# A change to a kernel

A Trainium2 kernel in raw Bass. Each change is traced through the code before it is run; then its result is given, and at the end why.

## The inputs

The reference program's inputs, by name, type and shape:

~~~text
x: float32 [16, 112, 256]
ctx_1024: float32 [16, 375, 256]
mask_Bx1xSxS2_if1: int32 [16, 1, 112, 375]
L0_attn_Wq: float32 [256, 256]
L0_attn_bq: float32 [256]
L0_attn_Wk: float32 [256, 256]
L0_attn_bk: float32 [256]
L0_attn_Wv: float32 [256, 256]
L0_attn_bv: float32 [256]
L0_attn_Wo: float32 [256, 256]
L0_xattn_Wq: float32 [256, 256]
L0_xattn_bq: float32 [256]
L0_xattn_Wk: float32 [256, 256]
L0_xattn_bk: float32 [256]
L0_xattn_Wv: float32 [256, 256]
L0_xattn_bv: float32 [256]
L0_xattn_Wo: float32 [256, 256]
L0_xattn_bo: float32 [256]
L0_ffn_gate_w: float32 [1024, 256]
L0_ffn_up_w: float32 [1024, 256]
L0_ffn_down_w: float32 [256, 1024]
L0_ffn_s_in: float32 [1]
L0_ffn_s_in_down: float32 [1]
~~~

## The kernel

This version passes the check below. Parts that the changes do not touch are left out, as marked.

~~~python
from contextlib import ExitStack
import concourse.bass as bass
from concourse import mybir
FP32, BF16, I32 = mybir.dt.float32, mybir.dt.bfloat16, mybir.dt.int32
RMAX = bass.bass_isa.ReduceOp.max
ALU, ACT, AX = mybir.AluOpType, mybir.ActivationFunctionType, mybir.AxisListType
B, TOK, D = 16, 112, 256
H, DH = 16, 16
KEYS = 375
NKC, KP = 3, 125
FF = 1024
P = 128
NE = D // P
# ... lines 14 to 38 left out
def wait(eng, sem, value):
    if isinstance(value, int) and value <= 0:
        return
    eng.wait_ge(sem, value)
def decoder_layer(nc, x, ctx_in, mask, a_wq, a_bq, a_wk, a_bk, a_wv, a_bv, a_wo,
                  c_wq, c_bq, c_wk, c_bk, c_wv, c_bv, c_wo, c_bo,
                  w_gate, w_up, w_down, s_in, s_in_down, out):
    with ExitStack() as stack:
# ... lines 47 to 53 left out
        xsx = keep("xsx", [TOK, B, D + 2])
        xs, mv = xsx[:, :, 0:D], xsx[:, :, D:D + 2]
# ... lines 56 to 65 left out
        identf = sb("identf", [P, P])
        own2 = sb("own2", [P, 2])
        cq, ck, cv, cwo = (sb(n, [P, NE, D]) for n in ("cq", "ck", "cv", "cwo"))
        cbq, cbk = (sb(n, [P, NE]) for n in ("cbq", "cbk"))
        cbv, cbo = sb("cbv", [KP, D]), sb("cbo", [TOK, D])
        ctx_sb = sb("ctx_sb", [KP, 2, NKC, D])
        mask_sb = sb("mask_sb", [TOK, 2, KEYS], I32)
        def two_heads(ap):
            return ap.rearrange("p (n s d) -> p n s d", s=2, d=DH)
# ... lines 75 to 80 left out
        HC = 2 * FF
        HBK, XBK = HC // BLK, 2 * D // BLK
        xn = sb("xn", [TOK, 2, D])
        xnT = sb("xnT", [P, 2, NE, TOK])
        qz = sb("qz", [P, 2, NE, 2, TOK])
        qT = sb("qT", [P, 2, NE, TOK])
        kT = sb("kT", [P, 2, NE, KEYS])
# ... lines 88 to 93 left out
        rden = sb("rden", [P, NKC, TOK])
        ctxT = sb("ctxT", [P, 2, NE, KEYS])
        gone = sb("gone", [TOK, NKC, KP], BF16)
        even, stays = sb("even", [KP, 2, NKC, TOK]), sb("stays", [KP, 2, NKC, TOK])
        flat = sb("flat", [KP, 2, NKC, D])
        plus_one = sb("plus_one", [KP, 1])
        ones, bv_parts = sb("ones", [P, KP], BF16), sb("bv_parts", [P, D], BF16)
        bv_rest, bv_part = sb("bv_rest", [KP, D]), sb("bv_part", [KP, D], BF16)
        g6, rg = sb("g6", [P, 2]), sb("rg", [P, 2])
        g6_x = sb("g6_x", [P, XBK])
        rg_x = sb("rg_x", [P, XBK])
        x_half = sb("x_half", [P, NT])
        scores = attention.enter_context(nc.psum_tensor("scores", [P, 4, 512], FP32))
        wide = attention.enter_context(nc.psum_tensor("wide", [P, 2, 512], FP32))
        small = attention.enter_context(nc.psum_tensor("small", [P, 512], FP32))
        head_out = attention.enter_context(nc.psum_tensor("head_out", [P, 512], FP32))
        one = ExitStack()
        def sa(name, shape, dt=FP32):
            return one.enter_context(nc.sbuf_tensor("a_" + name, shape, dt))
        raw = sa("raw", [P, 4, NE, D])
        wqT, wkT, wvT, woT = (sa(n, [P, NE, D]) for n in ("wqT", "wkT", "wvT", "woT"))
        raw_w = sa("raw_w", [P, 3, 2 * FF])
        abq, abk, abv = (sa(n, [P, NE]) for n in ("bq", "bk", "bv"))
        bv_cols, bv_row = sa("bv_cols", [P, NE, TOK]), sa("bv_row", [TOK, D])
        bq_own = sa("bq_own", [P, 2, NE])
# ... lines 119 to 126 stand in the diff
        wmax, gmax, glob, g6w, rgw = (sa(n, [P, 3]) for n in ("wmax", "gmax", "glob", "g6w", "rgw"))
        WC = FF
        WBK = WC // BLK
        w_amax = sa("w_amax", [P, 3, 2 * WBK])
        w_sc, w_su, w_dq, w_inv = (sa("w_" + n, [P, WBK]) for n in ("sc", "su", "dq", "inv"))
        w_sm, w_sc8 = sa("w_sm", [P, WBK], BF16), sa("w_sc8", [P, 2, WBK], BF16)
        w_t, w_mag, w_r = sa("w_t", [P, WC]), sa("w_mag", [P, WC], BF16), sa("w_r", [P, WC], BF16)
# ... lines 134 to 143 stand in the diff
        ld_b, ld_c, ld_g, ld_v = sem("ld_b"), sem("ld_c"), sem("ld_g"), sem("ld_v")
# ... lines 145 to 150 stand in the diff
        def rows_of(t):
            return 0 if t == 1 else t - LAG
        def weight_bank(n):
            return s_ps[:, n] if n < 3 else ho_ps[:]
        def weight_part(t, w, i):
            n, half = i // 2, i % 2
            return t[:, n, half * WC:(half + 1) * WC]
        def in_blocks(ap):
            return ap.rearrange("p (n s) -> p n s", s=BLK)
        def over_blocks(ap):
            return ap.unsqueeze(2).to_broadcast([P, WBK, BLK])
        xt = sb("xt", [P, NT, D])
        x_stat, x_mv = sb("x_stat", [P, NT, 6]), sb("x_mv", [P, NT, 2])
        x_varp, x_rstd, x_shift_t = (sb(n, [P, NT]) for n in ("x_varp", "x_rstd", "x_sh"))
        x_unit, x_t = sb("x_unit", [P, 2 * D]), sb("x_t", [P, 2 * D])
        x_mag, x_r = sb("x_mag", [P, 2 * D], BF16), sb("x_r", [P, 2 * D], BF16)
        x_amax, x_sc, x_su, x_dq, x_inv = (sb("x_" + n, [P, XBK]) for n in ("amax", "sc", "su", "dq", "inv"))
        x_sm, x_sc8 = sb("x_sm", [P, XBK], BF16), sb("x_sc8", [P, 2, XBK], BF16)
        qx = sb("qx", [P, NT, D], BF16)
        gateT, upT = sb("gateT", [P, NE, FF], BF16), sb("upT", [P, NE, FF], BF16)
        downT = sb("downT", [P, FF // P, D], BF16)
        unit = sb("unit", [P, 2, HC])
        unit_t = work[:, 0:HC]
        mag = work[:, HC:HC + HC // 2].bitcast(BF16)
# ... lines 175 to 179 left out
        ores = sb("ores", [P, 2, 2, D])
# ... lines 181 to 184 left out
        def xT_ps(p):
            return wide[:, 0 if p < 2 else 1].bitcast(BF16)[:, 0:2 * D].rearrange("p (a c t) -> p a c t", a=2, c=NE)
# ... lines 187 to 189 left out
        y_last = (scores[:, 2, 0:D], head_out[:, 0:D])
        last_T_ps = (wide[:, 1], scores[:, 3])
        HALF_T = FF // P // 2
        gone_T = head_out[0:KP, D:].bitcast(BF16)[:, 0:NKC * TOK]
# ... lines 194 to 209 left out
        def pair_values(rows, r, kc, h):
            return v[0:rows, r, kc, h // 2, h % 2:h % 2 + 2, :].rearrange("p s d -> p (s d)")
# ... lines 212 to 237 left out
        s = {n: sem("c_" + n) for n in (
            "xn", "biased", "gone", "gone_ps", "gone_read", "flat", "xnT_ps", "small_read", "q_ps", "qz",
            "ctxT_ps", "wide_read", "k_ps", "v_ps", "s_ps", "max", "sm_ps", "exp", "rden", "prob",
# ... lines 241 to 246 left out
        with nc.Block() as block:
            @block.sync
            def _(sp):
# ... lines 250 to 258 left out
                for n, w in enumerate((w_gate, w_up)):
                    sp.dma_start(raw_w[:, n].rearrange("p (n e) -> p n e", e=D),
# ... lines 261 to 265 left out
                sp.dma_start(cbo[:], c_bo.unsqueeze(0).to_broadcast([TOK, D])).then_inc(ld_c, 16)
                with nc.allow_non_contiguous_dma(reason="biases, one value per partition"):
                    for dst, bias in ((cbq, c_bq), (cbk, c_bk)):
                        sp.dma_start(dst[:], bias.rearrange("(a p) -> p a", p=P)).then_inc(ld_c, 16)
# ... lines 270 to 273 left out
                for n in range(B + 2):
# ... lines 275 to 279 left out
                    if n >= 2:
                        sp.wait_ge(s["x2"], n - 1)
                        for b, row, tile, off, rows in pieces():
                            if b == n - 2:
                                sp.dma_start(xt[off:off + rows, tile, :], xs[row:row + rows, b, :]
                                             ).then_inc(x_in[tile // 2], 16)
                rows = out.rearrange("b t d -> (b t) d").rearrange("(n p) d -> p n d", p=P)
                for p in range(NPT - 1):
                    sp.wait_ge(s["out"], p + 1)
                    sp.dma_start(rows[:, 2 * p:2 * p + 2, :], ores[:, p % 2]).then_inc(stored[p % 2], 16)
                for a in range(2):
                    sp.wait_ge(s["out"], NPT + a)
                    sp.dma_start(rows[:, NT - 2 + a, :], ores[:, (NPT - 1) % 2, a]).then_inc(stored[(NPT - 1) % 2], 16)
# ... lines 293 to 295 left out
            def _(pool):
                pool.memset(identf[:], 0.0).then_inc(a_s["link_p"], 1)
                pool.memset(identb[:], 0.0).then_inc(a_s["link_p"], 1)
                pool.memset(own2[:], SCALE).then_inc(a_s["link_p"], 1)
                pool.wait_ge(a_s["link_p"], 3)
                for m in (identf, identb):
# ... lines 302 to 310 left out
                for n in range(4):
                    rows = own2[32 * n:32 * n + 32]
                    chain(pool.affine_select(out=rows, in_=rows, compare_op=ALU.is_ge, fill=0.0, base=0,
                                             pattern=[[-DH, 2]], channel_multiplier=1))
                    chain(pool.affine_select(out=rows, in_=rows, compare_op=ALU.is_ge, fill=0.0, base=DH - 1,
                                             pattern=[[DH, 2]], channel_multiplier=-1))
                pool.sem_inc(a_s["rows"], 1)
# ... lines 318 to 323 left out
                pool.wait_ge(a_s["bv_row"], 1)
# ... lines 325 to 336 left out
                def own_queries(q):
                    b, r, _ = q
                    wait(pool, s["s_ps"], 3 * b - 3)
                    wait(pool, s["small_read"], 2 * b + 2)
                    pool.tensor_tensor(qz[:, r], qT[:, r].unsqueeze(2).to_broadcast([P, NE, 2, TOK]),
                                       own2[:].unsqueeze(1).unsqueeze(3).to_broadcast([P, NE, 2, TOK]),
                                       ALU.mult).then_inc(s["qz"], 1)
                def output_bias(q):
                    b, r, _ = q
                    pool.wait_ge(s["xn"], b + 1)
                    pool.tensor_tensor(xs[:, b, :], xs[:, b, :], cbo[:], ALU.add).then_inc(s["biased"], 1)
# ... lines 348 to 392 left out
                for t in range(B + LAG + 1):
                    if t < B:
                        pool.wait_ge(a_s["xn"], t + 1)
                        pool.tensor_tensor(xs[:, t, :], xs[:, t, :], bv_row[:], ALU.add).then_inc(a_s["biased"], 1)
# ... lines 397 to 453 left out
            def _(dve):
# ... lines 455 to 458 left out
                dve.memset(a_v[:, :, :, 1, :], 0.0)
# ... lines 460 to 510 left out
                dve.wait_ge(a_s["rows"], 1)
                for n in range(2):
                    dve.tensor_scalar(bq_own[:, n], abq[:], own2[:, n:n + 1], None, ALU.mult)
                dve.tensor_scalar(bv_cols[:], abv[:].unsqueeze(2).to_broadcast([P, NE, TOK]), 1.0, None, ALU.mult
                                  ).then_inc(a_s["bv_cols"], 1)
                def row_max(b, u):
                    dve.wait_ge(a_s["s1_ps"], b + 1)
                    wait(dve, a_s["mT_ps"], b)
                    dve.tensor_reduce(mpad[:].rearrange("p g (j r) -> p j g r", r=32)[:, 2 * u:2 * u + 2, :, 2],
                                      s_ps[0:TOK, 2 * u:2 * u + 2, 0:4 * TOK].rearrange("p j (g k) -> p j g k", g=4),
# ... lines 521 to 527 left out
                def a_residual(b):
                    dve.wait_ge(a_s["y_ps"], b + 1)
                    dve.wait_ge(a_s["biased"], b + 1)
# ... lines 531 to 593 left out
                def key_max(q, kc):
                    b, r, _ = q
                    wait(dve, s["s_ps"], 3 * b + kc + 1)
# ... lines 597 to 614 left out
                def residual(q):
                    b, r, _ = q
                    wait(dve, s["y_ps"], b + 1)
                    wait(dve, s["biased"], b + 1)
                    dve.tensor_tensor(xs[:, b, :], small[0:TOK, 0:D], xs[:, b, :], ALU.add).then_inc(s["x2"], 1)
# ... lines 620 to 699 left out
                def rounded(p, with_x):
                    first, second = slice(0, FF), slice(FF, HC)
                    dve.wait_ge(s["mag"], 2 * p + 1)
                    link(dve.scalar_tensor_tensor(out=unit_t[:, first], in0=mag[:, first], scalar=FP4_SHIFT,
                                                  in1=unit_t[:, first], op0=ALU.max, op1=ALU.add))
# ... lines 705 to 709 left out
                    link(dve.scalar_tensor_tensor(out=r16[:, first], in0=mag[:, first], scalar=FP4_SHIFT, in1=unit_t[:, first],
# ... lines 711 to 715 left out
                def rounded_last():
                    p = NPT - 1
                    first, second = slice(0, FF), slice(FF, HC)
                    dve.wait_ge(s["inv"], p + 1)
                    dve.wait_ge(s["hT_ps"], 2 * p - 2)
                    for a, c in enumerate((first, second)):
# ... lines 722 to 724 left out
                    link(dve.scalar_tensor_tensor(out=unit_t[:, first], in0=mag[:, first], scalar=FP4_SHIFT,
                                                  in1=unit_t[:, first], op0=ALU.max, op1=ALU.add))
# ... lines 727 to 729 left out
                    link(dve.scalar_tensor_tensor(out=r16[:, first], in0=mag[:, first], scalar=FP4_SHIFT, in1=unit_t[:, first],
# ... lines 731 to 775 left out
                for n in range(B):
                    new, now, old, older = (in_turn(n + i) for i in (1, 0, -1, -2))
                    first, second = pair_begun(n), pair_begun(n - 1)
# ... lines 779 to 804 left out
                    if n == B - 1:
                        x_statistics(first)
                        x_variance(first)
# ... lines 808 to 814 left out
                    if first is not None and n < B - 1:
                        x_statistics(first)
                        x_variance(first)
# ... lines 818 to 856 left out
            def _(act):
                act.dma_start(raw[:, 1], whole(a_wk)).then_inc(ld_w[1], 16)
                with nc.allow_non_contiguous_dma(reason="biases, one value per partition"):
                    for dst, bias in ((abq, a_bq), (abk, a_bk), (abv, a_bv)):
                        act.dma_start(dst[:], bias.rearrange("(a p) -> p a", p=P)).then_inc(ld_b, 16)
                act.dma_start(raw[:, 3], whole(a_wo)).then_inc(ld_w[3], 16)
                act.dma_start(cbv[:], c_bv.unsqueeze(0).to_broadcast([KP, D])).then_inc(ld_v, 16)
                for n, g in enumerate((s_in, s_in_down)):
                    act.dma_start(gs[:, n:n + 1], g.unsqueeze(0).to_broadcast([P, 1])).then_inc(ld_g, 16)
                def a_normal(b):
                    act.wait_ge(a_s["shift"], b // XG + 1)
                    wait(act, a_s["xnT_ps"], b - 1)
                    act.activation(a_xn[:, b % 2], xs[:, b, :], ACT.Identity, bias=mv[:, b, 0:1],
                                   scale=rstd[:, b, 0:1]).then_inc(a_s["xn"], 1)
                def weight_copy(n, dst):
                    act.wait_ge(a_s["w_ps"], n + 1)
                    act.copy(dst[:].rearrange("p a b -> p (a b)"), weight_bank(n)).then_inc(a_s["w_sb"], 1)
# ... lines 874 to 880 left out
                def normal(b):
                    act.wait_ge(a_s["shift2"], b // XG + 1)
                    wait(act, s["xnT_ps"], b - 1)
                    act.activation(xn[:, b % 2], xs[:, b, :], ACT.Identity, bias=mv[:, b, 0:1],
                                   scale=rstd[:, b, 0:1]).then_inc(s["xn"], 1)
                def input_copy(q):
                    b, r, _ = q
                    wait(act, s["xnT_ps"], b + 1)
                    wait(act, s["q_ps"], b - 1)
                    act.copy(xnT[:, r].rearrange("p a t -> p (a t)"), inputs(b)[:, 0:NE * TOK]).then_inc(s["small_read"], 1)
                def context_copy(q):
                    b, r, _ = q
                    wait(act, s["ctxT_ps"], b + 1)
                    wait(act, s["v_ps"], b - 1)
                    act.copy(ctxT[:, r], wide[:, :, 0:KEYS]).then_inc(s["wide_read"], 1)
                def values(q):
                    b, r, _ = q
                    wait(act, s["v_ps"], b + 1)
                    wait(act, s["pv"], 3 * b - 3)
                    act.copy(v[0:KP, r, :, :, 0:3:2, :].rearrange("p k n s d -> p (k n) s d"),
                             wide[0:KP].rearrange("p a b -> p (a b)")[:, 0:NKC * D].rearrange("p (n s d) -> p n s d", s=2, d=DH)
                             ).then_inc(s["wide_read"], 1)
                def flat_values(q):
                    b, r, _ = q
                    wait(act, s["wide_read"], values_read(b))
                    act.copy(flat[:, r].rearrange("p k (n s d) -> p (k n) s d", s=2, d=DH),
                             v[0:KP, r, :, :, 0:3:2, :].rearrange("p k n s d -> p (k n) s d")).then_inc(s["flat"], 1)
                def queries(q):
                    b, r, _ = q
                    wait(act, s["q_ps"], b + 1)
                    wait(act, s["qz"], b - 1)
                    for m in range(NE):
                        last = act.activation(qT[:, r, m], inputs(b)[:, m * TOK:(m + 1) * TOK],
                                              ACT.Identity, bias=cbq[:, m:m + 1])
                    last.then_inc(s["small_read"], 1)
                def output_copy(q):
# ... lines 917 to 920 left out
                    act.copy(oT[:, r].rearrange("p g t -> p (g t)"), head_out[:, 0:NE * TOK]).then_inc(s["oT"], 1)
                def masks(q):
                    b, r, _ = q
                    wait(act, s["gone_ps"], b + 1)
                    act.copy(even[:, r].rearrange("p c t -> p (c t)"), masks_T(b))
                    act.activation(stays[:, r].rearrange("p c t -> p (c t)"), masks_T(b), ACT.Identity, bias=plus_one[:, 0:1],
                                   scale=-float(H)).then_inc(s["gone_read"], 1)
                def keys(q, m):
                    b, r, _ = q
                    wait(act, s["k_ps"], 2 * b + m + 1)
                    wait(act, s["s_ps"], 3 * b - 3)
                    last = act.activation(kT[:, r, m], wide[:, m, 0:KEYS], ACT.Identity, bias=cbk[:, m:m + 1])
                    if m == NE - 1:
                        last.then_inc(s["wide_read"], 1)
                def x_normal(p):
                    act.wait_ge(s["x_shift"], p + 1)
                    wait(act, s["x_t"], p)
                    for a in range(2):
                        t = 2 * p + a
                        act.activation(x_unit[:, a * D:(a + 1) * D], xt[:, t, :], ACT.Identity,
                                       bias=x_shift_t[:, t:t + 1], scale=x_rstd[:, t:t + 1]).then_inc(s["x_norm"], 1)
                def x_shift_of(p):
                    act.wait_ge(s["x_rstd"], p + 1)
                    act.activation(x_minus[:], x_rstd[:, 2 * p:2 * p + 2], ACT.Identity, scale=-1.0).then_inc(s["link_a"], 1)
                    act.wait_ge(s["link_a"], p + 1)
                    for a in range(2):
                        t = 2 * p + a
                        last = act.activation(x_shift_t[:, t:t + 1], x_mv[:, t, 0:1], ACT.Identity, scale=x_minus[:, a:a + 1])
                    last.then_inc(s["x_shift"], 1)
                def x_magnitude(p):
                    act.wait_ge(s["x_t"], p + 1)
                    wait(act, s["x_r"], p)
                    act.activation(x_mag[:], x_t[:], ACT.Abs, scale=FP4_SHIFT).then_inc(s["x_mag"], 1)
                def input_T_copy(p):
                    act.wait_ge(s["xT_ps"], p + 1)
                    wait(act, s["up_ps"], 2 * p)
                    act.copy(xT[:], xT_ps(p)).then_inc(s["xT"], 1)
                def last_T_copy(i):
                    act.wait_ge(s["hT_ps"], 2 * (NPT - 1) + 2 + i)
                    act.copy(hT[:, 1, i * HALF_T:(i + 1) * HALF_T, :].rearrange("p c t -> p (c t)"),
                             last_T_ps[i].bitcast(BF16)[:, 0:HALF_T * P]).then_inc(s["hT"], 1)
                def gated(p, a):
                    n = 2 * p + a
                    act.wait_ge(s["gate_ps"], n + 1)
                    wait(act, s["hidden"], n - 1)
                    act.activation(silu[:, a].rearrange("p (c f) -> p c f", c=2), gate_ps, ACT.Silu,
                                   scale=alpha[:, 0:1]).then_inc(s["silu"], 1)
                def magnitude(p, a):
                    c = slice(a * FF, (a + 1) * FF)
                    act.wait_ge(s["t"], 2 * p + a + 1)
                    act.activation(mag[:, c], unit_t[:, c], ACT.Abs, scale=FP4_SHIFT).then_inc(s["mag"], 1)
                def x_rounded_copy(p):
                    act.wait_ge(s["x_round_ps"], p - (NPT - 2) + 1)
                    act.wait_ge(s["x_q"], p)
                    act.activation(x_r[:], round_ps, ACT.Identity, scale=-1.0).then_inc(s["x_round_read"], 1)
                def rounded_copy(p, c):
                    act.wait_ge(s["round_ps"], 2 * p + c + 1)
                    wait(act, s["qh"], 2 * p)
                    act.activation(r16[:, FF + c * RC:FF + (c + 1) * RC], round_ps, ACT.Identity, scale=-1.0
                                   ).then_inc(s["round_read"], 1)
                def hidden_T_copy(p, a):
                    act.wait_ge(s["hT_ps"], 2 * p + a + 1)
                    wait(act, s["d_ps"], p)
                    act.copy(hT[:, a], hT_ps).then_inc(s["hT"], 1)
                weight_copy(0, wqT)
                weight_copy(1, wkT)
                a_normal(0)
                weight_copy(2, wvT)
# ... lines 989 to 995 stand in the diff
                    act.copy(mT[:], mT_ps).then_inc(a_s["mT"], 1)
                def a_exp(b):
                    act.wait_ge(a_s["s2_ps"], b + 1)
                    wait(act, a_s["pv"], b)
                    for u in range(2):
                        act.activation(ex[:, 2 * u:2 * u + 2].rearrange("p j g q -> p j (g q)"),
# ... lines 1002 to 1020 stand in the diff
                act.wait_ge(a_s["bv_cols"], 1)
                a_queries_keys(0)
                a_values(0)
                weight_copy(3, woT)
                a_input_copy(1)
                a_normal(2)
                maxima_copy(0)
                a_queries_keys(1)
                a_values(1)
                a_input_copy(2)
                a_exp(0)
                a_queries_keys(2)
                a_values(2)
                act.wait_ge(a_s["bv_ps"], 1)
                act.copy(bv_row[:], a_y_ps).then_inc(a_s["bv_row"], 1)
# ... lines 1036 to 1043 stand in the diff
                    if t == B + 1:
                        normal(1)
                        keys(in_turn(0), 0)
                    maxima_copy(b)
# ... lines 1048 to 1058 stand in the diff
                    if 0 <= i < WN and not second:
                        act.wait_ge(a_s["w_t"], i + 1)
                        act.activation(w_mag[:], w_t[:], ACT.Abs, scale=FP4_SHIFT).then_inc(a_s["w_mag"], 1)
                    if t == B - 2:
                        act.wait_ge(ld_c, 16 * 7)
                        normal(0)
                    if t == B + 1:
                        keys(in_turn(0), 1)
                for n in range(B):
                    new, now, old = in_turn(n + 1), in_turn(n), in_turn(n - 1)
                    second, fourth = pair_begun(n - 1), early(n, 3)
                    if fourth is not None:
                        x_magnitude(fourth)
                    if now:
                        half_exp(now, 0, 0)
                        half_exp(now, 0, 1)
                        values(now)
                    if second is not None:
                        x_shift_of(second)
                        x_normal(second)
                    if new:
                        input_copy(new)
                        context_copy(new)
                    if now:
                        half_exp(now, 1, 0)
# ... lines 1084 to 1136 left out
                        x_rounded_copy(NPT - 3 + k // 2)
            @block.tensor
            def _(pe):
                def a_weight_T(n):
                    pe.wait_ge(ld_w[n], 16)
                    for c in range(NE):
                        for a in range(NE):
                            o = (c * NE + a) * P
                            last = pe.transpose(weight_bank(n)[:, o:o + P], raw[:, n, a, c * P:(c + 1) * P], identf[:])
                    last.then_inc(a_s["w_ps"], 1)
                def idle_products(count, bank, moving):
                    for _ in range(count):
                        pe.matmul(bank, identb[:], moving, start=True, stop=True, skip_group_check=True)
                pe.wait_ge(a_s["made"], 2)
                idle_products(44, ho_ps[:, 0:P], identb[:])
                for n in range(3):
                    a_weight_T(n)
                idle_products(16, ho_ps[:, 0:P], identb[:])
                def score_rows(b):
                    pe.wait_ge(a_s["qz"], b + 1)
                    wait(pe, a_s["exp"], 2 * b)
                    for j in range(4):
                        pe.matmul(s_ps[0:TOK, j, 0:4 * TOK], aux[32 * j:32 * j + 2],
                                  corner[32 * j:32 * j + 2].rearrange("p g k -> p (g k)"), start=True, stop=False,
                                  skip_group_check=True)
# ... lines 1162 to 1169 stand in the diff
                    for j in range(4):
                        pe.matmul(s_ps[0:TOK, j, 0:4 * TOK], aux[32 * j:32 * j + 3],
                                  mT[32 * j:32 * j + 3].rearrange("p g q -> p (g q)"), start=True, stop=False,
                                  skip_group_check=True)
# ... lines 1174 to 1181 stand in the diff
                    pe.wait_ge(a_s["exp"], 2 * b + 2)
                    pe.wait_ge(a_s["v"], b + 1)
                    wait(pe, a_s["oT"], b)
                    for c in range(NE):
                        for n in range(2):
                            for j in range(4):
                                pe.matmul(ho_ps[32 * j:32 * j + 32, c * TOK:(c + 1) * TOK],
                                          a_v[:, b % 4, 4 * c + j, n:n + 2].rearrange("p s d -> p (s d)"),
                                          ex[:, j, 2 * c + n], start=(c == 0 and n == 0), stop=(n == 1),
                                          skip_group_check=True)
                    for n in range(2):
                        for j in range(4):
                            last = pe.matmul(ho_ps[32 * j:32 * j + 32, NE * TOK:2 * NE * TOK].rearrange("p (c q) -> p c q", c=NE),
                                             both[:, n:n + 2].rearrange("p s d -> p (s d)"), ex[:, j, n:4:2],
                                             start=False, stop=(n == 1), skip_group_check=True)
                    last.then_inc(a_s["pv"], 1)
                def a_input_T(b):
                    pe.wait_ge(a_s["xn"], b + 1)
                    wait(pe, a_s["v"], b)
                    for c in range(NE):
# ... lines 1202 to 1207 stand in the diff
                    for g in range(4):
                        last = pe.transpose(mT_ps[:, g], mpad[:, g], identb[0:TOK, 0:TOK])
                    last.then_inc(a_s["mT_ps"], 1)
                def projected(b, n, w):
                    if n == 0:
                        pe.wait_ge(a_s["xnT"], b + 1)
                        wait(pe, a_s["qz"], b)
# ... lines 1215 to 1221 stand in the diff
                def a_project(b):
                    pe.wait_ge(a_s["oT"], b + 1)
                    wait(pe, a_s["mT"], min(b + 2, B))
                    for c in range(NE):
# ... lines 1226 to 1233 stand in the diff
                    wait(pe, s["small_read"], acts.value())
                    wait(pe, s["x2"], projects.value())
                    wait(pe, s["w_sb"], pieces_read.value())
                def wide_free():
                    wait(pe, s["wide_read"], wide_uses.value())
                    wide_uses.n += 1
                def score(q, kc):
                    b, r, _ = q
                    wait(pe, s["exp"], 6 * b + 2 * kc)
                    if b == 0 and kc == 0:
                        pe.wait_ge(a_s["exp"], 2 * B)
                    for m in range(NE):
                        for j in range(4):
                            rows = slice(32 * j, 32 * j + 32)
                            last = pe.matmul(scores[0:KP, j % 2 * 2 + j // 2, m * 2 * TOK:(m + 1) * 2 * TOK],
                                             kT[rows, r, m, kc * KP:(kc + 1) * KP],
                                             qz[rows, r, m].rearrange("p s t -> p (s t)"),
                                             start=(m == 0), stop=False, skip_group_check=True)
                    last.then_inc(s["s_ps"], 1)
                def less_max(q, kc):
                    b, r, _ = q
                    wait(pe, s["max"], 3 * b + kc + 1)
                    for j in range(4):
                        last = pe.matmul(scores[0:KP, j, 0:4 * TOK], identb[0:KP, 0:KP],
                                         negmax[0:KP, :].unsqueeze(1).to_broadcast([KP, 4, TOK]),
                                         start=False, stop=True, skip_group_check=True)
                        if j % 2:
                            last.then_inc(s["sm_ps"], 1)
                def masked(q, kc):
# ... lines 1263 to 1267 left out
                    for c in range(NE):
                        pe.matmul(head_out[:, c * TOK:(c + 1) * TOK],
                                  flat[:, r, kc, c * P:(c + 1) * P],
                                  even[:, r, kc], start=(kc == 0 and c == 0), stop=False, skip_group_check=True)
                def head_outputs(q, kc, chunk):
# ... lines 1273 to 1275 left out
                    for n in range(2):
                        for j in range(4):
                            h = chunk * HM + 2 * j + n
                            last = pe.matmul(pair_output(h), pair_values(KP, r, kc, h), ex2[0:KP, kc, j % 2 * 4 + j // 2 * 2 + chunk, :, n],
                                             start=False, stop=(kc == NKC - 1 and n == 1), skip_group_check=True)
                    if chunk == NE - 1:
                        last.then_inc(s["pv"], 1)
                def mask_T(q):
                    b, r, _ = q
                    wait(pe, s["gone"], b + 1)
                    if b == 0:
                        pe.wait_ge(a_s["qz"], B)
# ... lines 1288 to 1292 left out
                def input_T(q):
                    b, r, _ = q
                    wait(pe, s["xn"], b + 1)
# ... lines 1296 to 1301 left out
                    for c in range(NE):
                        last = pe.transpose(inputs(b)[:, c * TOK:(c + 1) * TOK], xn[:, r, c * P:(c + 1) * P],
                                            identf[0:TOK, 0:TOK])
                    last.then_inc(s["xnT_ps"], 1)
                def query(q):
                    small_free()
                    acts.n += 1
                    for m in range(NE):
                        for c in range(NE):
                            last = pe.matmul(inputs(q[0])[:, m * TOK:(m + 1) * TOK], cq[:, c, m * P:(m + 1) * P],
                                             xnT[:, q[1], c, :], start=(c == 0), stop=(c == NE - 1))
                    last.then_inc(s["q_ps"], 1)
                def weight_T(i):
# ... lines 1315 to 1319 left out
                    for j in range(FF // P):
                        if n < 2:
                            src = q_w[:, n, j * D + half * P:j * D + (half + 1) * P]
# ... lines 1323 to 1327 left out
                def context_T(q):
# ... lines 1329 to 1334 left out
                    for c in range(NE):
                        for kc in range(NKC):
                            last = pe.transpose(wide[:, c, kc * KP:(kc + 1) * KP],
                                                ctx_sb[:, r, kc, c * P:(c + 1) * P], identf[0:KP, 0:KP])
# ... lines 1339 to 1346 left out
                def value_biases():
                    wide_free()
                    for m, n in ((0, 2), (1, 1)):
                        pe.matmul(wide[0:KP, m, 0:n * D], ones[0:65, :], bv_parts[0:65, :].unsqueeze(1).to_broadcast([65, n, D]),
                                  start=True, stop=False, skip_group_check=True)
                def value(q, kc):
                    out = wide[0:KP, kc // 2, (kc % 2) * D:(kc % 2 + 1) * D]
                    for c in range(NE):
                        last = pe.matmul(out, ctxT[:, q[1], c, kc * KP:(kc + 1) * KP], cv[:, c, :],
                                         start=False, stop=(c == NE - 1), skip_group_check=True)
                    if kc == NKC - 1:
                        last.then_inc(s["v_ps"], 1)
                def project(q, c):
# ... lines 1360 to 1364 left out
                    last = pe.matmul(small[0:TOK, 0:D], oT[:, r, c, :], cwo[:, c, :],
# ... lines 1366 to 1401 left out
                def x_rounding(p, k):
                    pe.wait_ge(s["x_t"], p + 1)
                    pe.wait_ge(s["round_read"], 2 * k - 2)
                    pe.matmul(round_ps, identf[:], x_t[:], start=True, stop=False, skip_group_check=True)
                    pe.wait_ge(s["x_sum"], p + 1)
                    pe.matmul(round_ps, identb[:], x_mag[:], start=False, stop=False, skip_group_check=True)
                    pe.matmul(round_ps, minus_identb[:], x_mag[:], start=False, stop=True, skip_group_check=True
                              ).then_inc(s["x_round_ps"], 1)
                def rounding(p, c):
# ... lines 1411 to 1415 left out
                    pe.matmul(round_ps, identf[:], unit_t[:, cols], start=True, stop=False, skip_group_check=True)
                    pe.wait_ge(s["larger"], p + 1)
                    pe.matmul(round_ps, identb[:], mag[:, cols], start=False, stop=False, skip_group_check=True)
                    pe.matmul(round_ps, minus_identb[:], mag[:, cols], start=False, stop=True, skip_group_check=True
# ... lines 1420 to 1456 left out
                def first_projections(t):
                    if t == 0:
                        pe.wait_ge(a_s["w_sb"], 2)
                    projected(t, 0, wqT)
                    projected(t, 1, wkT)
                def bias_products():
                    pe.wait_ge(a_s["w_sb"], 4)
                    pe.wait_ge(a_s["bv_cols"], 1)
                    for c in range(NE):
                        last = pe.matmul(a_y_ps, bv_cols[:, c], woT[:, c, :], start=(c == 0), stop=(c == NE - 1))
                    last.then_inc(a_s["bv_ps"], 1)
                a_input_T(0)
                first_projections(0)
                pe.wait_ge(a_s["w_sb"], 3)
                a_value(0)
                a_weight_T(3)
                pe.wait_ge(a_s["aux"], 1)
                score_rows(0)
                a_input_T(1)
                first_projections(1)
                maxima_T(0)
                a_value(1)
                score_columns(0)
                a_input_T(2)
                pe.wait_ge(a_s["mT"], 1)
                bias_products()
                first_projections(2)
                a_value(2)
# ... lines 1485 to 1490 stand in the diff
                        mask_T(in_turn(0))
# ... lines 1492 to 1517 stand in the diff
                    if now:
                        wait(pe, s["qz"], n + 1)
                        wait(pe, s["wide_read"], wide_uses.value())
                        score(now, 0)
                    if n == 0:
                        a_head_outputs(B - 1)
                        pe.wait_ge(s["bv_parts"], 1)
                    if now:
                        value_biases()
                        value(now, 0)
                    if n == 0:
                        less_max(now, 0)
                    if now:
                        value(now, 1)
                    if n > 0 and now:
                        less_max(now, 0)
                    if now:
                        value(now, 2)
                    if n == 0:
                        a_project(B - 1)
                    if old:
                        masked(old, 1)
                        head_outputs(old, 1, 0)
                        head_outputs(old, 1, 1)
# ... lines 1542 to 1633 left out
def kernel(**inputs):
# ... lines 1635 to 1644 left out
    args.append(nc.dram_tensor("out_x", (B, TOK, D), FP32, kind="ExternalOutput").ap())
# ... lines 1646 to 1648 left out
~~~

## The check

Each version is built for the chip and then run in the instruction-level simulator with its race detector on. The run must end, and the outputs must be finite and agree with the reference within bounds. A version can fail by a data race, a semaphore race, a deadlock, NaN or inf, wrong values, a read of memory that it has not written, or a refusal by the build. The simulator fills memory that was never written with NaN and refuses most reads of bytes that still belong to an earlier tile.

## Change 1, to the kernel above

~~~diff
--- before.py
+++ after.py
@@ -119,8 +119,8 @@
         aux, corner = sa("aux", [P, TOK], BF16), sa("corner", [P, 4, TOK], BF16)
         e_rows = sa("e_rows", [P, 3])
         mpad, mT = sa("mpad", [TOK, 4, P], BF16), sa("mT", [P, 4, TOK], BF16)
-        a_xn, a_xnT = sa("xn", [TOK, 2, D]), sa("xnT", [P, 2, NE, TOK])
-        a_qz, a_kT = sa("qz", [P, 3, 4, TOK]), sa("kT", [P, 3, NE, TOK])
+        a_xn, a_xnT = sa("xn", [TOK, 2, D]), sa("xnT", [P, NE, 2, TOK])
+        a_qz, a_kT = sa("qz", [P, 4, 4, TOK]), sa("kT", [P, 4, NE, TOK])
         a_v, both = sa("v", [TOK, 4, NPAIR, 3, DH]), sa("both", [TOK, 3, DH])
         ex = sa("ex", [TOK, 4, 4, TOK])
         a_rden, a_oT = sa("rden", [P, NE, TOK]), sa("oT", [P, NE, TOK])
@@ -134,10 +134,11 @@
         s_ps, qk_ps, xv_ps, my_ps, ho_ps = scores, wide[:, 0], wide[:, 1], small, head_out
         mT_ps = my_ps[:].bitcast(BF16)[:, 0:4 * TOK].rearrange("p (g q) -> p g q", g=4)
         a_y_ps = my_ps[0:TOK, D:2 * D]
-        v_ps = xv_ps[0:TOK, D:2 * D]
+        def value_ps(t):
+            return xv_ps[0:TOK, D:2 * D] if t < SINGLE or t % 2 else xv_ps[0:TOK, 0:D]
         a_s = {n: sem("a_" + n) for n in (
             "made", "aux", "rows", "link_d", "link_p", "stats", "rstd", "shift", "w_ps", "w_sb", "bv_cols", "bv_ps",
-            "bv_row", "xn", "biased", "xnT_ps", "xnT", "qk_ps", "qz", "v_ps", "v", "s1_ps", "max", "mT_ps", "mT", "s2_ps",
+            "bv_row", "xn", "biased", "xnT_ps", "xnT", "qk_ps", "pair_q_ps", "pair_q", "pair_k_ps", "qz", "v_ps", "v", "s1_ps", "max", "mT_ps", "mT", "s2_ps",
             "exp", "pv", "oT", "y_ps", "y_read", "w_max", "w_gmax", "w_inv", "w_t", "w_mag", "w_r", "w_q", "var2", "rstd2", "shift2")}
         ld_x = [sem(f"ld_x{g}") for g in range(4)]
         ld_w = [sem(f"ld_w{n}") for n in range(4)]
@@ -145,6 +146,9 @@
         ld_f = [sem(f"ld_f{n}") for n in range(3)]
         XG = B // 4
         LAG, WFIRST, WN = 2, 6, 6
+        SINGLE = 4
+        def pairs(t):
+            return (t - SINGLE) // 2
         one.close()
         def whole(ap):
             return ap.rearrange("(a p) e -> p a e", p=P)
@@ -989,7 +993,30 @@
                 def a_input_copy(t):
                     act.wait_ge(a_s["xnT_ps"], t + 1)
                     wait(act, a_s["v_ps"], t - 1)
-                    act.copy(a_xnT[:, t % 2].rearrange("p a t -> p (a t)"), xv_ps[:, 0:NE * TOK]).then_inc(a_s["xnT"], 1)
+                    act.copy(a_xnT[:, :, t % 2, :], xv_ps[:, 0:NE * TOK].rearrange("p (a t) -> p a t", a=NE)
+                             ).then_inc(a_s["xnT"], 1)
+                def pair_input_copy(t):
+                    act.wait_ge(a_s["xnT_ps"], t + 2)
+                    act.wait_ge(a_s["v_ps"], t)
+                    act.wait_ge(a_s["qk_ps"], SINGLE)
+                    wait(act, a_s["pair_k_ps"], pairs(t))
+                    act.copy(a_xnT[:].rearrange("p a b t -> p (a b t)"), xv_ps[:, 0:NE * 2 * TOK]).then_inc(a_s["xnT"], 2)
+                def pair_queries(t):
+                    act.wait_ge(a_s["pair_q_ps"], pairs(t) + 1)
+                    act.wait_ge(a_s["s2_ps"], t - 2)
+                    for g in range(4):
+                        m, n = g // 2, g % 2
+                        last = act.activation(a_qz[:, t % 4:t % 4 + 2, g],
+                                              qk_ps[:, m * 2 * TOK:(m + 1) * 2 * TOK].rearrange("p (b t) -> p b t", b=2),
+                                              ACT.Identity, bias=bq_own[:, n, m:m + 1], scale=own2[:, n:n + 1])
+                    last.then_inc(a_s["pair_q"], 1)
+                def pair_keys(t):
+                    act.wait_ge(a_s["pair_k_ps"], pairs(t) + 1)
+                    for m in range(NE):
+                        last = act.activation(a_kT[:, t % 4:t % 4 + 2, m],
+                                              qk_ps[:, m * 2 * TOK:(m + 1) * 2 * TOK].rearrange("p (b t) -> p b t", b=2),
+                                              ACT.Identity, bias=abk[:, m:m + 1])
+                    last.then_inc(a_s["qz"], 2)
                 def maxima_copy(b):
                     act.wait_ge(a_s["mT_ps"], b + 1)
                     wait(act, a_s["s2_ps"], b)
@@ -1002,19 +1029,18 @@
                                        s_ps[0:TOK, 2 * u:2 * u + 2, 0:4 * TOK], ACT.Exp).then_inc(a_s["exp"], 1)
                 def a_queries_keys(t):
                     act.wait_ge(a_s["qk_ps"], t + 1)
-                    wait(act, a_s["s2_ps"], t - 2)
                     for m in range(NE):
-                        act.activation(a_kT[:, t % 3, m], qk_ps[:, (NE + m) * TOK:(NE + m + 1) * TOK], ACT.Identity,
+                        act.activation(a_kT[:, t % 4, m], qk_ps[:, (NE + m) * TOK:(NE + m + 1) * TOK], ACT.Identity,
                                        bias=abk[:, m:m + 1])
                     for g in range(4):
                         m, n = g // 2, g % 2
-                        last = act.activation(a_qz[:, t % 3, g], qk_ps[:, m * TOK:(m + 1) * TOK], ACT.Identity,
+                        last = act.activation(a_qz[:, t % 4, g], qk_ps[:, m * TOK:(m + 1) * TOK], ACT.Identity,
                                               bias=bq_own[:, n, m:m + 1], scale=own2[:, n:n + 1])
                     last.then_inc(a_s["qz"], 1)
                 def a_values(t):
                     act.wait_ge(a_s["v_ps"], t + 1)
                     wait(act, a_s["pv"], t - 3)
-                    act.copy(a_v[:, t % 4, :, 0:3:2, :], two_heads(v_ps)).then_inc(a_s["v"], 1)
+                    act.copy(a_v[:, t % 4, :, 0:3:2, :], two_heads(value_ps(t))).then_inc(a_s["v"], 1)
                 a_input_copy(0)
                 a_normal(1)
                 act.wait_ge(ld_b, 48)
@@ -1036,8 +1062,11 @@
                 a_normal(3)
                 for t in range(3, B + LAG):
                     b = t - LAG
-                    if t < B:
+                    first = SINGLE <= t < B and t % 2 == 0
+                    if t < SINGLE:
                         a_input_copy(t)
+                    if first:
+                        pair_input_copy(t)
                     if t == B:
                         input_copy(in_turn(0))
                         masks(in_turn(0))
@@ -1048,11 +1077,17 @@
                     if t == B:
                         queries(in_turn(0))
                     a_exp(b)
+                    if t < SINGLE:
+                        a_queries_keys(t)
+                    if first:
+                        pair_queries(t)
+                    if SINGLE <= t < B and not first:
+                        pair_keys(t - 1)
                     if t < B:
-                        a_queries_keys(t)
                         a_values(t)
-                    if t < B - 1:
+                    if t < B - 1 and t % 2 == 1:
                         a_normal(t + 1)
+                        a_normal(t + 2)
                     if t == B:
                         context_copy(in_turn(0))
                     i, second = (t - WFIRST) // 2, (t - WFIRST) % 2
@@ -1162,8 +1197,8 @@
                     for g in range(4):
                         for j in range(4):
                             rows = slice(32 * j, 32 * j + 32)
-                            last = pe.matmul(s_ps[0:TOK, j, g * TOK:(g + 1) * TOK], a_qz[rows, b % 3, g],
-                                             a_kT[rows, b % 3, g // 2], start=False, stop=(g == 3), skip_group_check=True)
+                            last = pe.matmul(s_ps[0:TOK, j, g * TOK:(g + 1) * TOK], a_qz[rows, b % 4, g],
+                                             a_kT[rows, b % 4, g // 2], start=False, stop=(g == 3), skip_group_check=True)
                     last.then_inc(a_s["s1_ps"], 1)
                 def score_columns(b):
                     pe.wait_ge(a_s["mT"], b + 1)
@@ -1174,8 +1209,8 @@
                     for c in range(NE):
                         for j in range(4):
                             rows = slice(32 * j, 32 * j + 32)
-                            last = pe.matmul(s_ps[0:TOK, j, c * 2 * TOK:(c + 1) * 2 * TOK], a_kT[rows, b % 3, c],
-                                             a_qz[rows, b % 3, 2 * c:2 * c + 2].rearrange("p g q -> p (g q)"),
+                            last = pe.matmul(s_ps[0:TOK, j, c * 2 * TOK:(c + 1) * 2 * TOK], a_kT[rows, b % 4, c],
+                                             a_qz[rows, b % 4, 2 * c:2 * c + 2].rearrange("p g q -> p (g q)"),
                                              start=False, stop=(c == 1), skip_group_check=True)
                     last.then_inc(a_s["s2_ps"], 1)
                 def a_head_outputs(b):
@@ -1202,6 +1237,32 @@
                         last = pe.transpose(xv_ps[:, c * TOK:(c + 1) * TOK], a_xn[:, b % 2, c * P:(c + 1) * P],
                                             identf[0:TOK, 0:TOK])
                     last.then_inc(a_s["xnT_ps"], 1)
+                def pair_input_T(t):
+                    pe.wait_ge(a_s["xn"], t + 2)
+                    pe.wait_ge(a_s["v"], t)
+                    for c in range(NE):
+                        for i in range(2):
+                            o = (2 * c + i) * TOK
+                            last = pe.transpose(xv_ps[:, o:o + TOK], a_xn[:, i, c * P:(c + 1) * P], identf[0:TOK, 0:TOK])
+                    last.then_inc(a_s["xnT_ps"], 2)
+                def pair_projected(t, m, w):
+                    for c in range(NE):
+                        last = pe.matmul(qk_ps[:, m * 2 * TOK:(m + 1) * 2 * TOK], w[:, c, m * P:(m + 1) * P],
+                                         a_xnT[:, c].rearrange("p b t -> p (b t)"), start=(c == 0), stop=(c == NE - 1))
+                    return last
+                def pair_query(t, m):
+                    if m == 0:
+                        pe.wait_ge(a_s["xnT"], t + 2)
+                        pe.wait_ge(a_s["qz"], t)
+                    last = pair_projected(t, m, wqT)
+                    if m == NE - 1:
+                        last.then_inc(a_s["pair_q_ps"], 1)
+                def pair_key(t, m):
+                    if m == 0:
+                        pe.wait_ge(a_s["pair_q"], pairs(t) + 1)
+                    last = pair_projected(t, m, wkT)
+                    if m == NE - 1:
+                        last.then_inc(a_s["pair_k_ps"], 1)
                 def maxima_T(b):
                     pe.wait_ge(a_s["max"], 2 * b + 2)
                     wait(pe, a_s["y_read"], b - 1)
@@ -1215,7 +1276,7 @@
                     for m in range(NE):
                         o = (n * NE + m) * TOK
                         for c in range(NE):
-                            last = pe.matmul(qk_ps[:, o:o + TOK], w[:, c, m * P:(m + 1) * P], a_xnT[:, b % 2, c],
+                            last = pe.matmul(qk_ps[:, o:o + TOK], w[:, c, m * P:(m + 1) * P], a_xnT[:, c, b % 2, :],
                                              start=(c == 0), stop=(c == NE - 1))
                     if n == 1:
                         last.then_inc(a_s["qk_ps"], 1)
@@ -1226,8 +1287,10 @@
                         last = pe.matmul(a_y_ps, a_oT[:, c], woT[:, c, :], start=(c == 0), stop=(c == NE - 1))
                     last.then_inc(a_s["y_ps"], 1)
                 def a_value(b):
+                    if b >= SINGLE and b % 2 == 1:
+                        pe.wait_ge(a_s["v"], b)
                     for c in range(NE):
-                        last = pe.matmul(v_ps, a_xnT[:, b % 2, c], wvT[:, c, :], start=(c == 0), stop=(c == NE - 1))
+                        last = pe.matmul(value_ps(b), a_xnT[:, c, b % 2, :], wvT[:, c, :], start=(c == 0), stop=(c == NE - 1))
                     last.then_inc(a_s["v_ps"], 1)
                 acts, projects, wide_uses, pieces_read = Count(), Count(), Count(), Count()
                 def small_free():
@@ -1485,6 +1548,10 @@
                 for t in range(3, B + LAG):
                     b = t - LAG
                     score_rows(b)
+                    first = SINGLE <= t < B and t % 2 == 0
+                    other = SINGLE <= t < B and t % 2 == 1
+                    if first:
+                        pair_input_T(t)
                     if t == B:
                         pe.wait_ge(ld_c, 16 * 7)
                         input_T(in_turn(0))
@@ -1492,26 +1559,37 @@
                     a_head_outputs(b - 1)
                     if t == B + 1:
                         key(in_turn(0), 0, 0)
-                    if t < B:
+                    if other:
+                        a_value(t)
+                    if t < SINGLE:
                         a_input_T(t)
                     if b == 1:
                         pe.wait_ge(a_s["bv_row"], 1)
                     maxima_T(b)
-                    if t < B:
+                    if t < SINGLE:
                         projected(t, 0, wqT)
+                    if first:
+                        pair_query(t, 0)
+                    if other:
+                        pair_key(t - 1, 0)
                     if t == B:
                         query(in_turn(0))
                     if t == B + 1:
                         key(in_turn(0), 0, 1)
                     score_columns(b)
+                    if first:
+                        pair_query(t, 1)
+                    if other:
+                        pair_key(t - 1, 1)
                     a_project(b - 1)
                     if t == B:
                         context_T(in_turn(0))
                     if t == B + 1:
                         key(in_turn(0), 1, 0)
                         key(in_turn(0), 1, 1)
-                    if t < B:
+                    if t < SINGLE:
                         projected(t, 1, wkT)
+                    if t < SINGLE or first:
                         a_value(t)
                 for n in range(B):
                     new, now, old = in_turn(n + 1), in_turn(n), in_turn(n - 1)
~~~

### Trace

1. Hunks in order.
 - `a_xnT` becomes `[P, NE, 2, TOK]`. `a_qz` and `a_kT` go from 3 slots to 4.
 - `v_ps` becomes `value_ps(t)`: columns D:2D of `xv_ps` (`wide[:, 1]`) for t < 4 or odd t, columns 0:D for even t from 4. Three semaphores are added: `pair_q_ps`, `pair_q`, `pair_k_ps`. `SINGLE = 4` and `pairs(t)` are new.
 - ACT: `a_input_copy` uses the new layout. `pair_input_copy`, `pair_queries` and `pair_keys` are new. `a_queries_keys` loses its `s2_ps` wait and uses `t % 4`.
 - ACT loop: pair calls from t=4, and two `a_normal` calls on odd trips.
 - PE: scores index `b % 4`. `pair_input_T`, `pair_projected`, `pair_query` and `pair_key` are new. `a_value` gains a wait on odd b.
 - PE loop: the even trip transposes the pair and projects queries, the odd trip projects keys. `a_value` runs late on even trips and early on odd ones.

2. Shapes and space. Pair transposes write `o = (2 * c + i) * TOK`, ending at 448 of 512 columns. The copy flattens `a_xnT` as `(a b t)`, the same order. The product's moving operand is 224 wide; the two m parts end at column 448 of `qk_ps`. Each ACT output `[P, 2, TOK]` matches its input. Slot `t % 4` is 0 or 2 for even t, so `t % 4 + 2` is at most 4. Growth is 112·4·(4+2) = 2688 bytes per partition; the total cannot be formed from the printed lines.

3. Does any slot get overwritten early once the `s2_ps` wait is gone? `a_queries_keys` now runs only for t = 0..3, slots 0..3, each a first use. `pair_queries(4)` writes slots 0 and 1, last read by `score_columns(0)` and `score_columns(1)`. It waits `s2_ps >= 2`. At t=14 it writes slots 2 and 3, held by 10 and 11, and waits `s2_ps >= 12`, met by `score_columns(11)`. `score_rows` of those batches precedes on PE, whose matmuls complete in program order as the Trainium skill's TensorE page says. `pair_keys` follows on the same ACT queue behind that wait. Closed.

4. `a_xnT` reuse. `pair_input_copy(4)` overwrites both halves. Readers are batches 2 and 3: `v_ps >= 4` covers `a_value(3)`, `qk_ps >= 4` covers `projected(3, 1)`. At t=6 the readers are `pair_query(4)`, `pair_key(4)`, `a_value(4)` and `a_value(5)`. `v_ps >= 6` and `pair_k_ps >= pairs(6) = 1` cover all, since the query products precede the key products on PE. The first wait, `xnT_ps >= t + 2`, alone does the work.

5. `a_xn`. At t=3, `a_normal(4)` waits `xnT_ps >= 3` and `a_normal(5)` waits `>= 4`; `a_input_T(3)` brings it to 4. At t=5, `a_normal(6)` waits 5 and `a_normal(7)` waits 6; `pair_input_T(4)` adds 2 on its last transpose, giving 6. The last pair is normalized at t=13 (batches 14 and 15); t=15 fails `t < B - 1`. `pair_input_T(14)` waits `xn >= 16`, and 16 `a_normal` calls exist. Slot i=0 holds the even batch. Each batch is normalized once.

6. Bank `xv_ps`: can PE write while ACT reads? Even t=4: `pair_input_T` waits `v >= 4`, so `a_values(3)` has read. `a_value(4)` overwrites columns 0:256, just read by `pair_input_copy(4)`; it has no wait, but `pair_query(4, 0)` before it waited `xnT >= 6`, which that copy's `then_inc(a_s["xnT"], 2)` reaches. Odd t=5: `a_value(5)` waits `v >= 5`, after `a_values(4)`. Then `pair_input_T(6)` waits `v >= 6`. Every turn of the bank has a semaphore, whichever columns are used.

7. Bank `qk_ps`. `pair_query(4, 0)` waits `qz >= 4`, after `a_queries_keys(3)`. `pair_query(4, 1)` starts before any read, because `pair_queries` waits `pair_q_ps`, incremented on its last matmul. Its `start` clears bits only; the finished m=0 sums stay. `pair_key(4, 0)` waits `pair_q >= 1`. `pair_query(6, 0)` waits `qz >= 6`, given by the +2 in `pair_keys(4)`.

8. Do scores read queries and keys before they exist? `score_rows(4)` runs at t=6 and waits `qz >= 5`; the counter jumps 4 to 6 with `pair_keys(4)` on ACT trip 5. The queries finished before PE passed `pair_q >= 1` in `pair_key`. `mask_T` at t=16 waits `qz >= 16`: 4 + 6·2 = 16.

9. Deadlock, even trip t=6. PE runs `score_rows(4)`, which needs `exp >= 8` from ACT trip 5, then `pair_input_T(6)`, which needs `xn >= 8` and `v >= 6`, both from ACT trip 5. ACT begins trip 6 with `pair_input_copy(6)`. PE goes on to `a_head_outputs(3)`, `maxima_T(4)` and `pair_query(6, 0)`; ACT's `maxima_copy(4)` feeds `score_columns(4)`, then `pair_query(6, 1)`. ACT does `a_exp(4)`, `pair_queries(6)` (`s2_ps >= 4`), then `a_values(6)`, needing `v_ps >= 7` from the late `a_value(6)`. `a_project(3)` before it needs `mT >= 5`, from `maxima_copy(4)`, and `oT >= 4`, whose incrementing lines are omitted but follow `pv`.

10. Odd trip t=7. PE's `a_value(7)` needs `v >= 7` from ACT trip 6. `pair_key(6, 0)` needs `pair_q >= 2` from ACT trip 6. ACT's `pair_keys(6)` needs `pair_k_ps >= 2`, reached after `score_columns(5)`; ACT supplies that trip's `mT` earlier in `maxima_copy(5)`. `a_normal(8)` waits `xnT_ps >= 7`, already 8. No cycle. Trip 15 is the same, with `a_normal` skipped, and trips 16 and 17 enter no pair code.

11. Is an increment of 2 legal on a compute instruction? The Trainium skill's overview says compute semaphores go by 1 and DMA ones by 16. All thresholds fit steps of 2, and each of these semaphores is raised by one engine in order, so no wait is met by mixed increments. Whether the builder takes a 2 is not shown; `then_inc` takes a value, and DMA uses it with 16. This stays a residual doubt, not a finding.

12. Hand-over to the next phase. `context_T` writes both `wide` banks at t=16; its waits are omitted. PE has already passed `qz >= 16` in `mask_T` for bank 0. The old phase's last read of bank 1 is still `a_values(15)` on ACT trip 15, raising `v` to 16. Whether the omitted lines wait for that cannot be read here, but the diff moves neither that read's bank nor its final count.

13. Weighing. Slots, banks and counts close, and no cycle appears. The riskiest new access is `a_value(t)` for even t writing columns 0:D over the transposed pair; `pe.wait_ge(a_s["xnT"], t + 2)` in `pair_query` closes it. Residual doubts are the increment of 2, the unseen space total and the omitted lines. The forecast is a pass.

Verdict before the run: it passes the check (chance of passing: 85 in 100).

### Result

The version passed the check. It also gave the right result on a Trainium2 chip.

## Why change 1 passed

A near version failed with a data race:

~~~text
PsumBankConflict: PSUM bank conflict (core 0): PE WRITE(wide) and the earlier Activation READ(wide) both use PSUM bank 5, partitions 0-31, and nothing orders them: the earlier instruction is Activation instruction #66 and engine PE is only synchronized with Activation instructions through #61.
Prior Instruction I-2403 : ACT TensorCopy wait:S[a_pv]>=1 out=[dt.float32@a_v_set:[[1536, 112], [48, 8], [32, 2], [1, 16]]] in=[dt.float32@wide_set+512:[[1024, 112], [1, 256]]]  update:S[a_v]++1
[cut]
~~~

From that version to this one:

~~~diff
--- before.py
+++ after.py
@@ -1288,4 +1288,6 @@
                     last.then_inc(a_s["y_ps"], 1)
                 def a_value(b):
+                    if b >= SINGLE and b % 2 == 1:
+                        pe.wait_ge(a_s["v"], b)
                     for c in range(NE):
                         last = pe.matmul(value_ps(b), a_xnT[:, c, b % 2, :], wvT[:, c, :], start=(c == 0), stop=(c == NE - 1))
~~~

It holds because the odd batch's early value product waits for the even batch's values to be read.

In the PE loop, `if other:` puts `a_value(t)` right after `a_head_outputs(b - 1)`. `value_ps` gives batch 4 columns 0:D of `xv_ps` and batch 5 columns D:2D, both in one PSUM bank. The skill's PSUM page decides the case: two engines collide on bank × quadrant, even at disjoint columns.

In the near version `a_value` lacked `pe.wait_ge(a_s["v"], b)`. The message's Activation read has `wait:S[a_pv]>=1` and 256 columns from `wide_set+512`. That is `a_values(4)`, whose `pv` threshold is 4 - 3 = 1 and whose operand is `xv_ps[0:TOK, 0:D]`. The PE write is not named; it is likely `a_value(5)`.

On trip 5, `score_rows(3)` and `a_head_outputs(2)` wait `exp >= 6`, which `a_exp(2)` gives on ACT trip 4. The four activations of `pair_queries(4)` and then `a_values(4)` follow it, which fits the printed gap from #61 to #66.

Before the change, each batch's `a_input_T` waited `wait(pe, a_s["v"], b)` ahead of its writes. An odd paired batch has no such transpose of its own, so `a_value` carries the wait: `v >= 5` is reached only when `a_values(4)` completes.

The trace in hindsight. The forecast was right. Step 6 decided it: "`a_value(5)` waits `v >= 5`, after `a_values(4)`" is the order whose absence the near version's message reports. 

Step 13 ranked the even `a_value(t)` as the riskiest access; the run that failed broke at the odd turn, which step 6 had closed in one sentence.

The result settles three doubts: the build accepts the increments of 2 of step 11, although the overview page says compute semaphores go by 1; the space of step 2 fits; and the omitted waits of step 12 suffice for the checker. The run on the chip also gave the right result. Steps 2, 9 and 12 leaned in part on left-out lines and said so or left the total open.

To carry over. When work is paired so that every second batch loses its own transpose, check that its next PE write still waits for the other engine's last read of that PSUM bank. Disjoint columns of the bank do not make the two accesses safe.
